# A change to a kernel

A Trainium2 kernel in raw Bass. Each change is traced through the code before it is run; then its result is given, and at the end why.

## The inputs

From the reference program:

~~~python
kernel_name = 'mk_seq_preln_d1_jaxref_r4_6e9f82'
~~~

The reference program's inputs, by name, type and shape:

~~~text
L0_attn_u: float32 [4, 2048, 256]
L0_attn_W_in: float32 [1024, 256]
L0_attn_b_in: float32 [1024]
L0_attn_W_x: float32 [48, 512]
L0_attn_b_x: float32 [48]
L0_attn_W_dt: float32 [512, 16]
L0_attn_b_dt: float32 [512]
L0_attn_A_log: float32 [512, 16]
L0_attn_D: float32 [512]
L0_attn_W_out: float32 [256, 512]
L0_attn_b_out: float32 [256]
L0_ffn_Wg: float32 [4, 256]
L0_ffn_bg: float32 [4]
L0_ffn_Wi: float32 [1024, 256]
L0_ffn_Wo: float32 [256, 1024]
L0_ffn_A: float32 [4, 4, 256]
L0_ffn_B: float32 [4, 1024, 4]
~~~

## The kernel

This version passes the check below. Parts that the changes do not touch are left out, as marked.

~~~python
from contextlib import ExitStack
import concourse.bass as bass
from concourse import mybir
F32 = mybir.dt.float32
F32R = mybir.dt.float32r
ALU = mybir.AluOpType
ACT = mybir.ActivationFunctionType
AX = mybir.AxisListType.X
P = 128
BATCH, SEQ, D = 4, 2048, 256
DI, NS, RANK = 512, 16, 16
FF, NE, LR = 1024, 4, 4
T = 512
NC = BATCH * SEQ // T
TT = T // P
KD = D // P
M = DI // P
J = P // 32
KG = NS // 4
STEPS = M * KG
UNITS = STEPS * J
NF = FF // P
NP = 2 * TT
EPS = 1e-5
BIG = 1e18
PE_SIDE = [
# ... lines 27 to 43 left out
ACT_SIDE = [
# ... lines 45 to 61 left out
DVE_SIDE = [
# ... lines 63 to 79 left out
POOL_SIDE = [
# ... lines 81 to 97 left out
SP_SIDE = [
# ... lines 99 to 115 left out
BANKS = 3
POOL_STEPS = [s for s in range(STEPS) if s % 3]
V_PAIRS = [(s, h) for s in range(STEPS) for h in range(2) if h == 0 or s not in POOL_STEPS]
BANK_JOBS = "ABCDEFGHIJTK"
LAST_H = 9
LOOP_FROM, LOOP_TO = 2, NC - 2
PHASE = {"pre": 0, "main": 1, "post": 2, "late": 3}
def split_table(table):
    rows = [[[x.strip() for x in part.split(",") if x.strip()] for part in row.split("|")] for row in table]
    return [row + [[]] * (J - len(row)) for row in rows]
SIDE = {"pe": split_table(PE_SIDE), "act": split_table(ACT_SIDE), "dve": split_table(DVE_SIDE),
        "pool": split_table(POOL_SIDE), "sp": split_table(SP_SIDE)}
def bank_jobs():
    return [x for row in SIDE["pe"] for part in row for x in part if x[0] in BANK_JOBS]
def place(engine, name):
    for s, row in enumerate(SIDE[engine]):
        for j, part in enumerate(row):
            for x in part:
                if x.startswith(name):
                    return J * s + j + UNITS * PHASE[x.split()[1]]
# ... lines 136 to 150 left out
def parts_of(c):
    got = set()
    if 0 <= c < NC:
        got.add("main")
    if c + 1 < NC:
        got.add("pre")
    if 0 <= c - 1 < NC:
        got.add("post")
    if 0 <= c - 2 < NC:
        got.add("late")
    return got
BANK = assign_banks()
AHEAD = {"pre": 1, "main": 0, "post": -1, "late": -2}
PE_PHASE = {x[:2]: x.split()[1] for x in bank_jobs()}
def used(name, c, ahead):
    def count(at):
        n = 0
        for body in range(-1, at + 1):
            for x in bank_jobs():
                if x.split()[1] in parts_of(body) and BANK[x[:2]] == BANK[name]:
                    n += 1
                if body == at and x[:2] == name:
                    break
        return n
    off = ahead - AHEAD[PE_PHASE[name]]
    if isinstance(c, int):
        return count(c + off)
    first, slope = count(LOOP_FROM + off), count(LOOP_FROM + 1 + off) - count(LOOP_FROM + off)
    assert all(count(x + off) == first + (x - LOOP_FROM) * slope for x in range(LOOP_FROM, LOOP_TO))
    return c * slope + (first - LOOP_FROM * slope)
def block_program(nc, u, w_in, b_in, w_x, b_x, w_dt, b_dt, a_log, d_skip, w_out, b_out, w_ga, b_g, w_i, w_o,
                  lora_b, ident_in, nsum_in, tri_in, out):
    with ExitStack() as ctx:
        def sb(name, shape, dt=F32):
            return ctx.enter_context(nc.sbuf_tensor(name, shape, dt))
        def sem(name):
            return ctx.enter_context(nc.semaphore(name))
        bc_dram = nc.dram_tensor("bc_scratch", (2, NS, T), F32, kind="Internal").ap()
        rep_dram = nc.dram_tensor("rep_scratch", (2, M, P, T), F32, kind="Internal").ap()
        w_in_sb = sb("w_in_sb", [P, KD, 2 * DI])
        w_x_sb = sb("w_x_sb", [P, M, P])
        w_dt_st = sb("w_dt_st", [P, DI], F32R)
        w_out_sb = sb("w_out_sb", [P, M, D])
        w_ga_sb = sb("w_ga_sb", [P, KD, NE + NE * LR])
        w_i_sb = sb("w_i_sb", [P, KD, FF])
        w_o_sb = sb("w_o_sb", [P, NF, D])
        lora_st = sb("lora_st", [P, FF], F32R)
        ident = sb("ident", [P, P])
        nsum = sb("nsum", [P, 32])
        tri = sb("tri", [P, TT, NE, NE])
        b_in_sb = sb("b_in_sb", [P, 2 * M])
# ... lines 202 to 213 left out
        dt_st = sb("dt_st", [P, T], F32R)
        z_dt = sb("z_dt", [P, 2, T])
        e_dt = sb("e_dt", [P, 2, T])
        z_gate = [sb(f"z_gate{i}", [P, T]) for i in range(2)]
        e_gate = sb("e_gate", [P, T])
        gated = [sb(f"gated{i}", [P, M, T]) for i in range(2)]
        b_rep = sb("b_rep", [P, KG, T])
        c_rep = sb("c_rep", [P, KG, T])
        dt_rep = [sb(f"dt_rep{i}", [P, J, T]) for i in range(2)]
        dx_rep = [sb(f"dx_rep{i}", [P, J, T]) for i in range(2)]
# ... lines 224 to 251 left out
        eq = sb("eq", [P, TT, NE, NE])
        sel = sb("sel", [P, 2, TT, NE])
        change = sb("change", [P, TT, NE])
        own2 = sb("own2", [P, TT, NE])
        wgt = [sb(f"wgt{i}", [P, 2, TT]) for i in range(2)]
        pk = sb("pk", [P, TT, 2, 2, 2, NE * LR])
        decay = ctx.enter_context(nc.psum_tensor("decay", [P, J, T], F32))
        y_ps = ctx.enter_context(nc.psum_tensor("y_ps", [P, T], F32))
        banks = [ctx.enter_context(nc.psum_tensor(f"bank{i}", [P, 512], F32)) for i in range(BANKS)]
        filled = [sem(f"filled{i}") for i in range(BANKS)]
        freed = [sem(f"freed{i}") for i in range(BANKS)]
        (w_first, w_later, zeroed, a_ready, raw_rounded, weights_split, xin_loaded, ln1_part, ln1_root, ln1_newton, xn_ready,
         dt_hi, exp_dt, log_dt, delta_ready, dx_ready, bc_stored, rep_stored, ln1_var, ln2_var, ln1_halved,
         ln2_halved) = (sem(n) for n in (
            "w_first", "w_later", "zeroed", "a_ready", "raw_rounded", "weights_split", "xin_loaded", "ln1_part", "ln1_root",
            "ln1_newton", "xn_ready", "dt_hi", "exp_dt", "log_dt", "delta_ready", "dx_ready",
            "bc_stored", "rep_stored", "ln1_var", "ln2_var", "ln1_halved", "ln2_halved"))
        rep_loaded = [sem(f"rep_loaded{i}") for i in range(2)]
        b_loaded = [sem(f"b_loaded{k}") for k in range(KG)]
        c_loaded = [sem(f"c_loaded{k}") for k in range(KG)]
        (decay_ready, input_ready, scan_done, state_kept, prod_vector, prod_pool, nsum_done, y_read, gated_ready,
         exp_z, clamp_z, log_z, sig_ready, silu_ready) = (sem(n) for n in (
            "decay_ready", "input_ready", "scan_done", "state_kept", "prod_vector", "prod_pool", "nsum_done", "y_read",
            "gated_ready", "exp_z", "clamp_z", "log_z", "sig_ready", "silu_ready"))
        (xr_loaded, ln2_part, ln2_root, ln2_newton, x2_ready, router, router_exp, r1_ready,
         z2_ready) = (sem(n) for n in (
            "xr_loaded", "ln2_part", "ln2_root", "ln2_newton", "x2_ready", "router", "router_exp",
            "r1_ready", "z2_ready"))
        sp_turn, dve_turn, last_sums = sem("sp_turn"), sem("dve_turn"), sem("last_sums")
        mask_step, second_step, weight_step = sem("mask_step"), sem("second_step"), sem("weight_step")
        weights_ready = sem("weights_ready")
        NEWTON_STEPS = 5
        def vector_products(c, s, h):
            return len(V_PAIRS) * c + V_PAIRS.index((s, h)) + 1
        def pool_products(c, s):
            return len(POOL_STEPS) * c + POOL_STEPS.index(s) + 1
        out_stored = [sem(f"out_stored{t}") for t in range(TT)]
        block = ctx.enter_context(nc.Block())
        def at_least(eng, s, value):
            if not (isinstance(value, int) and value <= 0):
                eng.wait_ge(s, value)
        def chunk_of(c, when):
            return c + AHEAD[when]
        def is_last(q):
            return isinstance(q, int) and q == NC - 1
        def odd_of(par, when):
            return (par + {"pre": 1, "main": 0, "post": 1, "late": 0}[when]) % 2
        def wait_filled(eng, name, c, when):
            eng.wait_ge(filled[BANK[name]], used(name, c, AHEAD[when]))
            return banks[BANK[name]], freed[BANK[name]]
        def wait_read(eng, c, when, letter, numbers, own=None):
            latest = {}
            for place_, job in enumerate(bank_jobs()):
                if job[0] == letter and int(job[1]) in numbers:
                    at = (-AHEAD[job.split()[1]], place_)
                    latest[BANK[job[:2]]] = max(latest.get(BANK[job[:2]], ((-9, 0), "")), (at, job[:2]))
            for b, (_, name) in latest.items():
                if b != own:
                    eng.wait_ge(freed[b], used(name, c, AHEAD[when]))
        def sweep(eng, body):
            for c in (-1, 0, 1):
                body(c, c % BATCH, parts_of(c))
            with eng.Fori(0, (NC - 4) // BATCH) as turn:
                for off in range(BATCH):
                    body(turn * BATCH + (2 + off), (2 + off) % BATCH, parts_of(2))
            for c in (NC - 2, NC - 1, NC, NC + 1):
                body(c, c % BATCH, parts_of(c))
        def side(engine, s, j, parts):
            for job in SIDE[engine][s][j]:
                if job.split()[1] in parts:
                    yield job[0], int(job[1]), job.split()[1], job
# ... lines 323 to 329 left out
        def wait_first(eng):
            eng.wait_ge(w_first, 16 * len(first_loads))
        def wait_later(eng):
            eng.wait_ge(w_later, 16 * len(later_loads))
        @block.sync
        def _(sp):
            sp.dma_start(xin[:], u[0].rearrange("(t p) d -> p t d", p=P)).then_inc(xin_loaded, 16)
            for dst, src in first_loads:
                sp.dma_start(dst, src).then_inc(w_first, 16)
            for dst, src in later_loads:
                sp.dma_start(dst, src).then_inc(w_later, 16)
            def load_rep(c, m):
                for kind, dst in enumerate((dt_rep, dx_rep)):
                    for n in range(4):
                        sp.dma_start(dst[m % 2][32 * n:32 * n + 32, :, :],
                                     rep_dram[kind, m].rearrange("(j d) t -> d j t", j=J)).then_inc(rep_loaded[m % 2], 16)
            def load_bc(which, k):
                dst, s = ((b_rep, b_loaded), (c_rep, c_loaded))[which]
                for n in range(4):
                    sp.dma_start(dst[32 * n:32 * n + 32, k, :],
                                 bc_dram[which, 4 * k + n:4 * k + n + 1, :].to_broadcast([32, T])).then_inc(s[k], 16)
            def waits(*needs):
                for s_, at in needs:
                    at_least(sp, s_, at)
                    if not isinstance(at, int):
                        sp.sem_inc(sp_turn, 1)
            def filled_by(name, c, ahead):
                return filled[BANK[name]], used(name, c, ahead)
            def read_by(name, c, ahead):
                return freed[BANK[name]], used(name, c, ahead)
            def store_rep(c, pair):
                back = [(rep_loaded[i], 256 * c - (128 if pair == 0 else 0)) for i in range(2)]
                waits(*back, (delta_ready, 2 * c + pair + 1), (dx_ready, 2 * c + pair + 1))
                for kind, src in enumerate((e_dt, z_dt)):
                    sp.dma_start(rep_dram[kind, 2 * pair:2 * pair + 2].rearrange("m p t -> p m t"),
                                 src[:]).then_inc(rep_stored, 16)
            def chunk_rows(dram, c):
                return dram[bass.ds(c, 1)]
            def store_out(t, when, job, c, par):
                dst = chunk_rows(out, chunk_of(c, when))
                waits(read_by(f"K{t}", c, AHEAD[when]))
                sp.dma_start(dst[:, t * P:(t + 1) * P, :].rearrange("o p d -> p (o d)"),
                             x1[odd_of(par, when)][:, t, :]).then_inc(out_stored[t], 16)
            def body(c, par, parts):
                def past(m):
                    return (decay_ready, UNITS * c + KG * J * m), (input_ready, STEPS * c + KG * m)
                def multiplied(at, s):
                    if s in POOL_STEPS:
                        return (prod_vector, vector_products(at, s, 0)), (prod_pool, pool_products(at, s))
                    return ((prod_vector, vector_products(at, s, 1)),)
                for s in range(STEPS):
                    m, k = divmod(s, KG)
                    if "main" in parts and s == 0:
                        if "post" in parts:
                            waits(*multiplied(c - 1, STEPS - 1))
                        load_bc(1, KG - 1)
                    if "main" in parts and k == 1 and m + 1 < M:
                        waits(*past(m), (rep_stored, 64 * c + 32 * (2 if m >= 1 else 1)))
                        load_rep(c, m + 1)
                    if "pre" in parts and s == 2 and (not isinstance(c, int) or c + 2 < NC):
                        src = chunk_rows(u, c + 2)
                        waits(filled_by("A1", c, 1))
                        sp.dma_start(xin[:], src.rearrange("o (t p) d -> p (o t) d", p=P)).then_inc(xin_loaded, 16)
                    if "main" in parts and s == 4:
                        store_rep(c, 1)
                    for _, t, when, job in side("sp", s, 0, parts):
                        store_out(t, when, job, c, par)
                    if "pre" in parts and s == 8:
                        back = [(x[kk], 64 * (c + 1)) for kk in range(KG) for x in (b_loaded, c_loaded)]
                        waits(read_by("C0", c, 1), *back)
                        sp.dma_start(bc_dram[0], dbc[16:32, :]).then_inc(bc_stored, 16)
                        sp.dma_start(bc_dram[1], dbc[48:64, :]).then_inc(bc_stored, 16)
                    if "main" in parts and s == 11:
                        src = chunk_rows(u, c)
                        if "post" in parts:
                            waits(filled_by("G1", c, -1))
                        sp.dma_start(xr[:], src.rearrange("o (t p) d -> p (o t) d", p=P)).then_inc(xr_loaded, 16)
                    if "pre" in parts and s == 13:
                        store_rep(c + 1, 0)
                        waits((rep_stored, 64 * (c + 1) + 32), *past(M - 1))
                        load_rep(c + 1, 0)
                    if "pre" in parts and s >= 12:
                        if s == 12:
                            waits((bc_stored, 32 * (c + 2)))
                        waits((input_ready, STEPS * c + s + 1))
                        load_bc(0, s - 12)
                        if s > 12:
                            if "main" in parts:
                                waits(*multiplied(c, s - 1))
                            load_bc(1, s - 13)
            sweep(sp, body)
            for t in range(TT):
                sp.wait_ge(out_stored[t], 16 * NC)
        @block.tensor
        def _(pe):
            wait_first(pe)
            def job_pe(letter, i, when, job, c, par):
                q, odd = chunk_of(c, when), odd_of(par, when)
                if letter == "S":
                    t, half = divmod(i, 2)
# ... lines 430 to 435 left out
                ps = banks[b]
                at_least(pe, freed[b], used(job[:2], c, AHEAD[when]) - 1)
                def needs(other, *numbers):
                    wait_read(pe, c, when, other, numbers, own=b)
                if letter in "AG":
                    pe.wait_ge(xn_ready if letter == "A" else x2_ready, TT * (q + 1))
                    src = xin if letter == "A" else xr
                    for t in range(TT):
# ... lines 444 to 512 left out
            def body(c, par, parts):
                if isinstance(c, int) and c == 0:
                    wait_later(pe)
                    pe.wait_ge(weights_split, 3)
                for s in range(STEPS):
                    for job in side("pe", s, 0, parts):
                        job_pe(*job, c, par)
                    if s >= 2 and "main" in parts:
                        sum_states(c, s - 2)
                    if s < 2 and "post" in parts:
                        sum_states(c - 1, STEPS - 2 + s)
                    for job in side("pe", s, 1, parts):
                        job_pe(*job, c, par)
            sweep(pe, body)
        @block.scalar
        def _(act):
# ... lines 529 to 535 left out
            def job_act(letter, i, when, job, c, par):
                q, odd = chunk_of(c, when), odd_of(par, when)
                big = not isinstance(q, int)
                if letter == "A":
                    ps, free = wait_filled(act, job[:2], c, when)
                    nc.scalar.copy(xn_t[odd][:, i, :], ps[:]).then_inc(free, 1)
                elif letter == "B":
                    at_least(act, y_read, M * (q - 2) + i + 1 if big or q >= 2 else 0)
                    at_least(act, dx_ready, 2 * (q - 1) if big or q >= 2 else 0)
                    ps, free = wait_filled(act, job[:2], c, when)
                    nc.scalar.activation(x_t[odd][:, i, :], ps[:], ACT.Identity, bias=b_in_sb[:, i:i + 1]).then_inc(free, 1)
                elif letter == "C":
                    at_least(act, bc_stored, 32 * q)
                    ps, _ = wait_filled(act, job[:2], c, when)
                    nc.scalar.activation(dbc[:], ps[:], ACT.Identity, bias=b_x_sb[:, 0:1])
                    nc.scalar.activation(dt_st[:], ps[:], ACT.Identity, bias=b_x_sb[:, 0:1]).then_inc(dt_hi, 1)
                elif letter == "D":
                    if i % 2 == 0:
                        at_least(act, rep_stored, 64 * q + 32 * (i // 2))
                    ps, free = wait_filled(act, job[:2], c, when)
                    nc.scalar.activation(z_dt[:, i % 2, :], ps[:], ACT.Relu, bias=b_dt_sb[:, i:i + 1])
                    nc.scalar.activation(e_dt[:, i % 2, :], ps[:], ACT.Abs, bias=b_dt_sb[:, i:i + 1]).then_inc(free, 1)
                elif letter == "L":
                    wait_read(act, c, when, "D", (2 * i, 2 * i + 1))
                    nc.scalar.activation(e_dt[:], e_dt[:], ACT.Exp, scale=-1.0).then_inc(exp_dt, 1)
                elif letter == "M":
                    act.wait_ge(exp_dt, 2 * q + i + 1)
                    nc.scalar.activation(e_dt[:], e_dt[:], ACT.Ln, bias=1.0).then_inc(log_dt, 1)
                elif letter == "E":
                    at_least(act, gated_ready, M * q + i - 1)
                    ps, _ = wait_filled(act, job[:2], c, when)
                    nc.scalar.activation(z_gate[i % 2][:], ps[:], ACT.Identity, bias=b_in_sb[:, M + i:M + i + 1])
                    nc.scalar.activation(ps[:], ps[:], ACT.Exp, scale=-1.0, bias=nb_z[:, i:i + 1]).then_inc(exp_z, 1)
                elif letter == "Z":
                    act.wait_ge(clamp_z, M * q + i + 1)
                    at_least(act, silu_ready, M * q + i)
                    b = BANK[f"E{i}"]
                    nc.scalar.activation(e_gate[:], banks[b][:], ACT.Ln).then_inc(freed[b], 1)
                    wait_read(act, c, when, "E", [i])
                    nc.scalar.activation(e_gate[:], e_gate[:], ACT.Exp, scale=-1.0).then_inc(sig_ready, 1)
                elif letter == "R":
                    ve, rs, var, root = (ve1, rs1, ln1_var, ln1_root) if i == 1 else (ve2, rs2, ln2_var, ln2_root)
                    act.wait_ge(var, q + 1)
                    nc.scalar.activation(rs[:], ve[:], ACT.Ln).then_inc(root, 1)
                    act.wait_ge(root, 2 * q + 1)
                    nc.scalar.activation(rs[:], rs[:], ACT.Exp, scale=-0.5).then_inc(root, 1)
                elif letter in "OQ":
                    src, dst, rs, nt, newton, done = ((xin, xin, rs1, nt1, ln1_newton, xn_ready) if letter == "O"
                                                      else (x1[odd], xr, rs2, nt2, ln2_newton, x2_ready))
                    act.wait_ge(newton, NEWTON_STEPS * (q + 1))
                    nc.scalar.activation(dst[:, i, :], src[:, i, :], ACT.Identity, scale=rs[:, i:i + 1],
# ... lines 587 to 597 left out
                elif letter == "J":
# ... lines 599 to 601 left out
                    if (i >= 2 or not isinstance(q, int) or q >= 1) and BANK[before] != BANK[job[:2]]:
                        act.wait_ge(filled[BANK[before]], used(before, c, AHEAD[when] - (i < 2)))
                    ps, _ = wait_filled(act, job[:2], c, when)
                    nc.scalar.activation(r1[i % 2][:], ps[:], ACT.Relu, scale=wgt[odd][:, 0, i // 2:i // 2 + 1]).then_inc(r1_ready, 1)
# ... lines 606 to 610 left out
                elif letter == "T":
                    product = f"K{(i // 2 - 1) % TT}"
                    if (i >= 2 or not isinstance(q, int) or q >= 1) and BANK[product] != BANK[job[:2]]:
                        act.wait_ge(filled[BANK[product]], used(product, c, AHEAD[when] - (i < 2)))
                    ps, free = wait_filled(act, job[:2], c, when)
                    nc.scalar.copy(r_t[:, 4 * (i % 2):4 * (i % 2) + 4, :].rearrange("p f t -> p (f t)"), ps[:]).then_inc(free, 1)
            def body(c, par, parts):
                for s in range(STEPS):
                    m, k = divmod(s, KG)
                    for j in range(J):
                        if j in (0, 2) and s >= 1 and "main" in parts:
                            keep_state(c, par % BATCH, s - 1, j // 2)
                        if j in (0, 2) and s == 0 and "post" in parts:
                            keep_state(c - 1, (par - 1) % BATCH, STEPS - 1, j // 2)
                        if "main" in parts:
                            if j == 0 and k == 0:
                                act.wait_ge(rep_loaded[m % 2], 256 * c + 128 * (m // 2 + 1))
                            if j in (0, 2):
                                at_least(act, state_kept, 2 * (STEPS * c + s) - 1 + j // 2)
                            nc.scalar.activation(decay[:, j, :], dt_rep[m % 2][:, j, :], ACT.Exp,
                                                 scale=a_sb[:, J * s + j:J * s + j + 1]).then_inc(decay_ready, 1)
                        for job in side("act", s, j, parts):
                            job_act(*job, c, par)
            def keep_state(c, b, s, h):
                js = slice(2 * h, 2 * h + 2)
                if h == 1 and s in POOL_STEPS:
                    act.wait_ge(scan_done, UNITS * c + J * (s + 1))
                    last = hs[s % 4][:, js, T - 1]
                else:
                    act.wait_ge(prod_vector, vector_products(c, s, h))
                    last = decay[:, js, T - 1]
                nc.scalar.copy(state[:, b, J * s + 2 * h:J * s + 2 * h + 2], last).then_inc(state_kept, 1)
            sweep(act, body)
        @block.vector
        def _(dve):
            v = nc.vector
            v.memset(state[:], 0.0)
            for n, value in enumerate((EPS, -0.5, 1.5, -1.0)):
                last = v.memset(consts[:, n], value)
            last.then_inc(zeroed, 1)
            def split_weights(st, raw, done):
                v.tensor_copy(st[:], raw).then_inc(raw_rounded, 1)
                dve.wait_ge(raw_rounded, done)
                for lo in (32, 96):
                    last = v.tensor_tensor(st[lo:lo + 32], raw[lo:lo + 32], st[lo:lo + 32].bitcast(F32), ALU.subtract)
                last.then_inc(weights_split, 1)
            def split_lora(st, raw, done):
                for choice in range(2):
                    half = slice(64 * choice, 64 * choice + 64)
                    last = v.tensor_copy(st[half], raw[half, choice])
                last.then_inc(raw_rounded, 1)
                dve.wait_ge(raw_rounded, done)
                for choice in range(2):
                    rest = slice(64 * choice + 32, 64 * choice + 64)
                    last = v.tensor_tensor(st[rest], raw[rest, choice], st[rest].bitcast(F32), ALU.subtract)
                last.then_inc(weights_split, 1)
            def stats(i, q, src, st, mv, part):
                if i == 0:
                    for t in range(TT):
                        last = v.bn_stats(st[:, t, :], src[:, t, :])
                else:
                    dve.wait_ge(part, 2 * q + 1)
                    dve.sem_inc(dve_turn, 1)
                    for t in range(TT):
                        last = v.bn_aggr(mv[:, t, :], st[:, t, :])
                last.then_inc(part, 1)
            def job_dve(letter, i, when, job, c, par):
                q, odd = chunk_of(c, when), odd_of(par, when)
                if letter == "N":
                    if i == 0:
                        dve.wait_ge(xin_loaded, 16 * (q + 1))
                    stats(i, q, xin, st1, mv1, ln1_part)
                elif letter == "P":
                    if i == 0:
                        wait_read(dve, c, when, "F", range(TT))
                    stats(i, q, x1[odd], st2, mv2, ln2_part)
                elif letter == "C":
                    dve.wait_ge(dt_hi, q + 1)
                    b = BANK[job[:2]]
                    v.scalar_tensor_tensor(out=dt_st[64:128], in0=banks[b][64:128], scalar=b_x_sb[64:128, 0:1],
                                           in1=dt_st[64:128].bitcast(F32), op0=ALU.add,
                                           op1=ALU.subtract).then_inc(freed[b], 1)
                elif letter == "W":
                    dve.wait_ge(exp_z, M * q + i + 1)
                    b = BANK[f"E{i}"]
                    v.tensor_scalar(banks[b][:], banks[b][:], BIG, 1.0, ALU.min, ALU.add).then_inc(clamp_z, 1)
                elif letter == "Y":
                    dve.wait_ge(nsum_done, STEPS * q + KG * (i + 1))
                    v.scalar_tensor_tensor(out=gated[odd][:, i, :], in0=x_t[odd][:, i, :], scalar=d_sb[:, i:i + 1],
                                           in1=y_ps[:], op0=ALU.mult, op1=ALU.add).then_inc(y_read, 1)
                elif letter == "F":
                    if i == 0:
                        dve.wait_ge(xr_loaded, 16 * (q + 1))
                    at_least(dve, out_stored[i], 16 * (q - 1))
                    ps, free = wait_filled(dve, job[:2], c, when)
                    v.tensor_tensor(x1[odd][:, i, :], ps[:, 0:D], xr[:, i, :], ALU.add).then_inc(free, 1)
                elif letter == "K":
                    ps, free = wait_filled(dve, job[:2], c, when)
                    v.tensor_tensor(x1[odd][:, i, :], ps[:, 0:D], x1[odd][:, i, :], ALU.add).then_inc(free, 1)
                elif letter == "H":
# ... lines 711 to 713 left out
            def route(i, c, when, q):
# ... lines 715 to 724 left out
                if i == 0:
                    dve.wait_ge(filled[b], used("H0", c, AHEAD[when]))
                    v.tensor_tensor(lg[:], z[:, :, 0:NE], b_g_sb[:], ALU.add)
                    last = v.tensor_tensor(lgp, z[:, :, 0:NE], b_g_sb[:], ALU.add)
                else:
                    dve.wait_ge(mask_step, LAST_H * q + i)
                if i == 1:
                    v.tensor_reduce(mx[:], lg[:], AX, ALU.max)
# ... lines 733 to 746 left out
                elif i == 6:
                    v.tensor_tensor(own2[:], lgp, sel[:, 1], ALU.mult)
                    v.scalar_tensor_tensor(out=change[:], in0=rank, scalar=1.0, in1=sel[:, 0], op0=ALU.is_equal,
                                           op1=ALU.subtract)
                    last = v.tensor_tensor(msk[:, :, 0], low, sel[:, 0].unsqueeze(3).to_broadcast([P, TT, NE, LR]), ALU.mult)
                elif i == 7:
                    v.tensor_reduce(second, own2[:], AX, ALU.add)
                    last = v.tensor_tensor(msk[:, :, 1], low, change[:].unsqueeze(3).to_broadcast([P, TT, NE, LR]), ALU.mult)
                elif i >= 8:
                    flat = ps[:, 256:384].rearrange("p (t w) -> p t w", w=NE * LR)
                    both = [P, 2 * TT, 2, NE * LR]
                    parts_ = pk[:].rearrange("p t a b c w -> p (t a) b c w")
                    if i == 8:
                        v.tensor_tensor(lm[:, :, NE], second, mx[:], ALU.subtract).then_inc(router, 1)
                        last = v.tensor_copy(parts_[:, :, :, 0].bitcast(F32R), flat.unsqueeze(2).to_broadcast(both))
                    else:
                        last = v.tensor_tensor(parts_[:, :, :, 1], flat.unsqueeze(2).to_broadcast(both), parts_[:, :, :, 0],
                                               ALU.subtract)
                last.then_inc(freed[b] if i == LAST_H else mask_step, 1)
            def weigh_choices(i, q, odd):
                if i == 0:
                    dve.wait_ge(router_exp, q + 1)
                    v.tensor_reduce(sm[:], pexp[:, :, 0:NE], AX, ALU.add).then_inc(weight_step, 1)
                else:
                    dve.wait_ge(weight_step, q + 1)
                    v.reciprocal(wgt[odd][:, 0], sm[:]).then_inc(second_step, 1)
            def times_c(c, s, h):
                if (s, h) not in V_PAIRS:
                    return
                k, js = s % KG, slice(2 * h, 2 * h + 2)
                dve.wait_ge(scan_done, UNITS * c + J * s + 2 * h + 2)
                if s < KG and h == 0:
                    dve.wait_ge(c_loaded[k], 64 * (c + 1))
                v.tensor_tensor(hs[s % 4][:, js, :], decay[:, js, :], c_rep[:, k, :].unsqueeze(1).to_broadcast([P, 2, T]),
                                ALU.mult).then_inc(prod_vector, 1)
            def scan(c, b, s, j):
                if j == 0:
                    dve.wait_ge(input_ready, STEPS * c + s + 1)
                dve.wait_ge(decay_ready, UNITS * c + J * s + j + 1)
                kept = j >= 2 and s in POOL_STEPS
                n = J * s + j
                v.tensor_tensor_scan(hs[s % 4][:, j, :] if kept else decay[:, j, :], decay[:, j, :], hs[s % 4][:, j, :],
                                     state[:, b, n:n + 1], ALU.mult, ALU.add).then_inc(scan_done, 1)
            def body(c, par, parts):
                for s in range(STEPS):
                    if "main" not in parts and "pre" in parts and s == 2:
                        wait_first(dve)
                        split_weights(w_dt_st, hs[1][:, 0, :], 1)
                    for j in range(J):
                        if "main" in parts:
                            scan(c, par % BATCH, s, j)
                            if j == 0 and s >= 1:
                                times_c(c, s - 1, 1)
                            elif j == 2:
                                times_c(c, s, 0)
                        if j == 0 and s == 0 and "post" in parts:
                            times_c(c - 1, STEPS - 1, 1)
                        for job in side("dve", s, j, parts):
                            job_dve(*job, c, par)
                if "main" not in parts and "pre" in parts:
                    wait_later(dve)
                    v.tensor_scalar(ones[:], ident[:], 0.0, 1.0, ALU.mult, ALU.add)
                    split_weights(b_out_st, raw_b_out, 2)
                    split_lora(lora_st, raw_lora, 3)
            sweep(dve, body)
        @block.gpsimd
        def _(pool):
            wait_later(pool)
            def job_pool(letter, i, when, job, c, par):
                q, odd = chunk_of(c, when), odd_of(par, when)
                g = nc.gpsimd
                if letter == "U":
                    pool.wait_ge(delta_ready, 2 * q + i + 1)
                    g.tensor_tensor(z_dt[:], e_dt[:], x_t[odd][:, 2 * i:2 * i + 2, :], ALU.mult).then_inc(dx_ready, 1)
                elif letter == "S":
                    pool.wait_ge(sig_ready, M * q + i + 1)
                    g.tensor_tensor(z_gate[i % 2][:], z_gate[i % 2][:], e_gate[:], ALU.mult).then_inc(silu_ready, 1)
                elif letter == "G":
                    pool.wait_ge(y_read, M * q + i + 1)
                    pool.wait_ge(silu_ready, M * q + i + 1)
                    g.tensor_tensor(gated[odd][:, i, :], gated[odd][:, i, :], z_gate[i % 2][:], ALU.mult).then_inc(gated_ready, 1)
                elif letter == "R" and is_last(q):
                    wait_read(pool, c, when, "J", [i])
                    g.tensor_tensor(r1[i % 2][:], r1[i % 2][:], r2[i % 2][:], ALU.add).then_inc(last_sums, 1)
                elif letter == "A":
                    var, mv, ve, nw, part, halved = ((ln1_var, mv1, ve1, nw1, ln1_part, ln1_halved) if i == 1
                                                     else (ln2_var, mv2, ve2, nw2, ln2_part, ln2_halved))
                    pool.wait_ge(part, 2 * (q + 1))
                    g.tensor_tensor(ve[:], mv[:, :, 1], consts[:, 0], ALU.add).then_inc(var, 1)
                    g.tensor_tensor(nw[:, 4], mv[:, :, 0], consts[:, 3], ALU.mult)
                    pool.wait_ge(var, q + 1)
                    g.tensor_tensor(nw[:, 3], ve[:], consts[:, 1], ALU.mult).then_inc(halved, 1)
                elif letter == "O":
                    rs, nt, nw, root, newton, halved = ((rs1, nt1, nw1, ln1_root, ln1_newton, ln1_halved) if i == 1
                                                        else (rs2, nt2, nw2, ln2_root, ln2_newton, ln2_halved))
                    pool.wait_ge(root, 2 * (q + 1))
                    g.tensor_tensor(nw[:, 0], rs[:], rs[:], ALU.mult).then_inc(newton, 1)
                    pool.wait_ge(newton, NEWTON_STEPS * q + 1)
                    pool.wait_ge(halved, q + 1)
                    g.tensor_tensor(nw[:, 1], nw[:, 0], nw[:, 3], ALU.mult).then_inc(newton, 1)
                    pool.wait_ge(newton, NEWTON_STEPS * q + 2)
                    g.tensor_tensor(nw[:, 2], nw[:, 1], consts[:, 2], ALU.add).then_inc(newton, 1)
                    pool.wait_ge(newton, NEWTON_STEPS * q + 3)
                    g.tensor_tensor(rs[:], rs[:], nw[:, 2], ALU.mult).then_inc(newton, 1)
                    pool.wait_ge(newton, NEWTON_STEPS * q + 4)
                    g.tensor_tensor(nt[:], nw[:, 4], rs[:], ALU.mult).then_inc(newton, 1)
                elif letter == "W":
                    pool.wait_ge(second_step, q + 1)
                    g.tensor_tensor(wgt[odd][:, 1], pexp[:, :, NE], wgt[odd][:, 0], ALU.mult).then_inc(weights_ready, 1)
                elif letter == "V":
                    pool.wait_ge(log_dt, 2 * q + i + 1)
                    g.tensor_tensor(e_dt[:], e_dt[:], z_dt[:], ALU.add).then_inc(delta_ready, 1)
            def times_b(c, par, s):
                m, k = divmod(s, KG)
                if k == 0:
                    pool.wait_ge(rep_loaded[m % 2], 256 * c + 128 * (m // 2 + 1))
                if m == 0:
                    pool.wait_ge(b_loaded[k], 64 * (c + 1))
                at_least(pool, nsum_done, STEPS * c + s - 3)
                nc.gpsimd.tensor_tensor(hs[s % 4][:], dx_rep[m % 2][:], b_rep[:, k, :].unsqueeze(1).to_broadcast([P, J, T]),
                                        ALU.mult).then_inc(input_ready, 1)
            def times_c(c, s):
                if s not in POOL_STEPS:
                    return
                k = s % KG
                pool.wait_ge(scan_done, UNITS * c + J * (s + 1))
                pool.wait_ge(state_kept, 2 * (STEPS * c + s + 1))
                if s < KG:
                    pool.wait_ge(c_loaded[k], 64 * (c + 1))
                nc.gpsimd.tensor_tensor(hs[s % 4][:, 2:4, :], hs[s % 4][:, 2:4, :],
                                        c_rep[:, k, :].unsqueeze(1).to_broadcast([P, 2, T]), ALU.mult).then_inc(prod_pool, 1)
            def body(c, par, parts):
                for s in range(STEPS):
                    if "main" in parts:
                        if s + 1 < STEPS:
                            times_b(c, par, s + 1)
                        elif "pre" in parts:
                            times_b(c + 1, par, 0)
                        if s >= 1:
                            times_c(c, s - 1)
                    if s == 0 and "post" in parts:
                        times_c(c - 1, STEPS - 1)
                    for job in side("pool", s, 0, parts):
                        job_pool(*job, c, par)
                if "main" not in parts and "pre" in parts:
                    times_b(0, par, 0)
            sweep(pool, body)
def kernel(**inputs):
    import numpy as _np
# ... lines 896 to 900 left out
    def blocks(a):
        return a.reshape(-1, P, a.shape[-1]).transpose(1, 0, 2)
# ... lines 903 to 920 left out
    arrays = dict(
# ... lines 922 to 925 left out
        lora_b=lora, ident_in=_np.eye(P, dtype=f32), nsum_in=_np.tile(_np.eye(32, dtype=f32), (4, 1)), tri_in=tri)
    nc = _bacc.Bacc("TRN2", target_bir_lowering=False, num_devices=1, dynamic_dma_scratch_size=2048)
    ins, args = {}, {}
    for name, a in arrays.items():
        ins[f"in_{name}"] = _np.ascontiguousarray(a)
        args[name] = nc.dram_tensor(f"in_{name}", a.shape, _mybir.dt.from_np(a.dtype), kind="ExternalInput").ap()
    out = nc.dram_tensor("out_x", (NC, T, D), _mybir.dt.from_np(_np.dtype(f32)), kind="ExternalOutput").ap()
# ... lines 933 to 937 left out
~~~

## The check

Each version is built for the chip and then run in the instruction-level simulator with its race detector on. The run must end, and the outputs must be finite and agree with the reference within bounds. A version can fail by a data race, a semaphore race, a deadlock, NaN or inf, wrong values, a read of memory that it has not written, or a refusal by the build. The simulator fills memory that was never written with NaN and refuses most reads of bytes that still belong to an earlier tile. The race detector takes semaphore waits and drains, with what follows from them, as order. Queue order serves between TensorE's matmuls and transposes, except in the row-tile case below; on another engine it does not order a compute instruction's write after an earlier compute instruction's read, whatever the distance. It also counts as data races, when nothing orders them, two engines on one PSUM bank and 32-partition quadrant, reads included; two matmuls from different row tiles of one tiling mode into one bank and quadrant; and two Pool instructions in which different Q7 cores both read or both write the same 16 partitions, the cores being counted from each operand's start partition. A wait on an engine's compute instruction covers its earlier compute instructions. Most reads of SBUF or PSUM bytes last written under another tensor's name are refused, padding included.

## Change 1, to the kernel above

~~~diff
--- before.py
+++ after.py
@@ -186,7 +186,7 @@
         def sem(name):
             return ctx.enter_context(nc.semaphore(name))
         bc_dram = nc.dram_tensor("bc_scratch", (2, NS, T), F32, kind="Internal").ap()
-        rep_dram = nc.dram_tensor("rep_scratch", (2, M, P, T), F32, kind="Internal").ap()
+        rep_dram = nc.dram_tensor("rep_scratch", (2, M, 32, J, T), F32, kind="Internal").ap()
         w_in_sb = sb("w_in_sb", [P, KD, 2 * DI])
         w_x_sb = sb("w_x_sb", [P, M, P])
         w_dt_st = sb("w_dt_st", [P, DI], F32R)
@@ -261,12 +261,14 @@
         filled = [sem(f"filled{i}") for i in range(BANKS)]
         freed = [sem(f"freed{i}") for i in range(BANKS)]
         (w_first, w_later, zeroed, a_ready, raw_rounded, weights_split, xin_loaded, ln1_part, ln1_root, ln1_newton, xn_ready,
-         dt_hi, exp_dt, log_dt, delta_ready, dx_ready, bc_stored, rep_stored, ln1_var, ln2_var, ln1_halved,
+         dt_hi, exp_dt, log_dt, delta_ready, dx_ready, bc_stored, ln1_var, ln2_var, ln1_halved,
          ln2_halved) = (sem(n) for n in (
             "w_first", "w_later", "zeroed", "a_ready", "raw_rounded", "weights_split", "xin_loaded", "ln1_part", "ln1_root",
             "ln1_newton", "xn_ready", "dt_hi", "exp_dt", "log_dt", "delta_ready", "dx_ready",
-            "bc_stored", "rep_stored", "ln1_var", "ln2_var", "ln1_halved", "ln2_halved"))
-        rep_loaded = [sem(f"rep_loaded{i}") for i in range(2)]
+            "bc_stored", "ln1_var", "ln2_var", "ln1_halved", "ln2_halved"))
+        rep_stored = [sem(f"rep_stored{m}") for m in range(M)]
+        dt_loaded = [sem(f"dt_loaded{i}") for i in range(2)]
+        dx_loaded = [sem(f"dx_loaded{i}") for i in range(2)]
         b_loaded = [sem(f"b_loaded{k}") for k in range(KG)]
         c_loaded = [sem(f"c_loaded{k}") for k in range(KG)]
         (decay_ready, input_ready, scan_done, state_kept, prod_vector, prod_pool, nsum_done, y_read, gated_ready,
@@ -339,15 +341,14 @@
             for dst, src in later_loads:
                 sp.dma_start(dst, src).then_inc(w_later, 16)
             def load_rep(c, m):
-                for kind, dst in enumerate((dt_rep, dx_rep)):
-                    for n in range(4):
-                        sp.dma_start(dst[m % 2][32 * n:32 * n + 32, :, :],
-                                     rep_dram[kind, m].rearrange("(j d) t -> d j t", j=J)).then_inc(rep_loaded[m % 2], 16)
+                for kind, dst, loaded in ((1, dx_rep, dx_loaded), (0, dt_rep, dt_loaded)):
+                    sp.dma_start(dst[m % 2][:],
+                                 rep_dram[kind, m].rearrange("d j t -> d (j t)").unsqueeze(0).to_broadcast(
+                                     [4, 32, J * T])).then_inc(loaded[m % 2], 16)
             def load_bc(which, k):
                 dst, s = ((b_rep, b_loaded), (c_rep, c_loaded))[which]
-                for n in range(4):
-                    sp.dma_start(dst[32 * n:32 * n + 32, k, :],
-                                 bc_dram[which, 4 * k + n:4 * k + n + 1, :].to_broadcast([32, T])).then_inc(s[k], 16)
+                sp.dma_start(dst[:, k, :],
+                             bc_dram[which, 4 * k:4 * k + 4, :].unsqueeze(1).to_broadcast([4, 32, T])).then_inc(s[k], 16)
             def waits(*needs):
                 for s_, at in needs:
                     at_least(sp, s_, at)
@@ -358,16 +359,17 @@
             def read_by(name, c, ahead):
                 return freed[BANK[name]], used(name, c, ahead)
             def store_rep(c, pair):
-                back = [(rep_loaded[i], 256 * c - (128 if pair == 0 else 0)) for i in range(2)]
+                back = [(loaded[i], 32 * c - (16 if pair == 0 else 0)) for loaded in (dt_loaded, dx_loaded) for i in range(2)]
                 waits(*back, (delta_ready, 2 * c + pair + 1), (dx_ready, 2 * c + pair + 1))
-                for kind, src in enumerate((e_dt, z_dt)):
-                    sp.dma_start(rep_dram[kind, 2 * pair:2 * pair + 2].rearrange("m p t -> p m t"),
-                                 src[:]).then_inc(rep_stored, 16)
+                for i in range(2):
+                    for kind, src in ((1, z_dt), (0, e_dt)):
+                        sp.dma_start(rep_dram[kind, 2 * pair + i].rearrange("d j t -> j d t"),
+                                     src[:, i, :]).then_inc(rep_stored[2 * pair + i], 16)
             def chunk_rows(dram, c):
                 return dram[bass.ds(c, 1)]
             def store_out(t, when, job, c, par):
                 dst = chunk_rows(out, chunk_of(c, when))
-                waits(read_by(f"K{t}", c, AHEAD[when]))
+                waits(read_by(f"K{t}", c, AHEAD[when]), (out_stored[t], 16 * chunk_of(c, when)))
                 sp.dma_start(dst[:, t * P:(t + 1) * P, :].rearrange("o p d -> p (o d)"),
                              x1[odd_of(par, when)][:, t, :]).then_inc(out_stored[t], 16)
             def body(c, par, parts):
@@ -384,7 +386,7 @@
                             waits(*multiplied(c - 1, STEPS - 1))
                         load_bc(1, KG - 1)
                     if "main" in parts and k == 1 and m + 1 < M:
-                        waits(*past(m), (rep_stored, 64 * c + 32 * (2 if m >= 1 else 1)))
+                        waits(*past(m), (rep_stored[m + 1], 32 * (c + 1)))
                         load_rep(c, m + 1)
                     if "pre" in parts and s == 2 and (not isinstance(c, int) or c + 2 < NC):
                         src = chunk_rows(u, c + 2)
@@ -395,7 +397,7 @@
                     for _, t, when, job in side("sp", s, 0, parts):
                         store_out(t, when, job, c, par)
                     if "pre" in parts and s == 8:
-                        back = [(x[kk], 64 * (c + 1)) for kk in range(KG) for x in (b_loaded, c_loaded)]
+                        back = [(x[kk], 16 * (c + 1)) for kk in range(KG) for x in (b_loaded, c_loaded)]
                         waits(read_by("C0", c, 1), *back)
                         sp.dma_start(bc_dram[0], dbc[16:32, :]).then_inc(bc_stored, 16)
                         sp.dma_start(bc_dram[1], dbc[48:64, :]).then_inc(bc_stored, 16)
@@ -406,7 +408,7 @@
                         sp.dma_start(xr[:], src.rearrange("o (t p) d -> p (o t) d", p=P)).then_inc(xr_loaded, 16)
                     if "pre" in parts and s == 13:
                         store_rep(c + 1, 0)
-                        waits((rep_stored, 64 * (c + 1) + 32), *past(M - 1))
+                        waits((rep_stored[0], 32 * (c + 2)), *past(M - 1))
                         load_rep(c + 1, 0)
                     if "pre" in parts and s >= 12:
                         if s == 12:
@@ -550,8 +552,7 @@
                     nc.scalar.activation(dbc[:], ps[:], ACT.Identity, bias=b_x_sb[:, 0:1])
                     nc.scalar.activation(dt_st[:], ps[:], ACT.Identity, bias=b_x_sb[:, 0:1]).then_inc(dt_hi, 1)
                 elif letter == "D":
-                    if i % 2 == 0:
-                        at_least(act, rep_stored, 64 * q + 32 * (i // 2))
+                    at_least(act, rep_stored[(i + 2) % M], 32 * (q + i // 2))
                     ps, free = wait_filled(act, job[:2], c, when)
                     nc.scalar.activation(z_dt[:, i % 2, :], ps[:], ACT.Relu, bias=b_dt_sb[:, i:i + 1])
                     nc.scalar.activation(e_dt[:, i % 2, :], ps[:], ACT.Abs, bias=b_dt_sb[:, i:i + 1]).then_inc(free, 1)
@@ -624,7 +625,7 @@
                             keep_state(c - 1, (par - 1) % BATCH, STEPS - 1, j // 2)
                         if "main" in parts:
                             if j == 0 and k == 0:
-                                act.wait_ge(rep_loaded[m % 2], 256 * c + 128 * (m // 2 + 1))
+                                act.wait_ge(dt_loaded[m % 2], 32 * c + 16 * (m // 2 + 1))
                             if j in (0, 2):
                                 at_least(act, state_kept, 2 * (STEPS * c + s) - 1 + j // 2)
                             nc.scalar.activation(decay[:, j, :], dt_rep[m % 2][:, j, :], ACT.Exp,
@@ -776,7 +777,7 @@
                 k, js = s % KG, slice(2 * h, 2 * h + 2)
                 dve.wait_ge(scan_done, UNITS * c + J * s + 2 * h + 2)
                 if s < KG and h == 0:
-                    dve.wait_ge(c_loaded[k], 64 * (c + 1))
+                    dve.wait_ge(c_loaded[k], 16 * (c + 1))
                 v.tensor_tensor(hs[s % 4][:, js, :], decay[:, js, :], c_rep[:, k, :].unsqueeze(1).to_broadcast([P, 2, T]),
                                 ALU.mult).then_inc(prod_vector, 1)
             def scan(c, b, s, j):
@@ -859,9 +860,9 @@
             def times_b(c, par, s):
                 m, k = divmod(s, KG)
                 if k == 0:
-                    pool.wait_ge(rep_loaded[m % 2], 256 * c + 128 * (m // 2 + 1))
+                    pool.wait_ge(dx_loaded[m % 2], 32 * c + 16 * (m // 2 + 1))
                 if m == 0:
-                    pool.wait_ge(b_loaded[k], 64 * (c + 1))
+                    pool.wait_ge(b_loaded[k], 16 * (c + 1))
                 at_least(pool, nsum_done, STEPS * c + s - 3)
                 nc.gpsimd.tensor_tensor(hs[s % 4][:], dx_rep[m % 2][:], b_rep[:, k, :].unsqueeze(1).to_broadcast([P, J, T]),
                                         ALU.mult).then_inc(input_ready, 1)
@@ -872,7 +873,7 @@
                 pool.wait_ge(scan_done, UNITS * c + J * (s + 1))
                 pool.wait_ge(state_kept, 2 * (STEPS * c + s + 1))
                 if s < KG:
-                    pool.wait_ge(c_loaded[k], 64 * (c + 1))
+                    pool.wait_ge(c_loaded[k], 16 * (c + 1))
                 nc.gpsimd.tensor_tensor(hs[s % 4][:, 2:4, :], hs[s % 4][:, 2:4, :],
                                         c_rep[:, k, :].unsqueeze(1).to_broadcast([P, 2, T]), ALU.mult).then_inc(prod_pool, 1)
             def body(c, par, parts):
~~~

### Trace

**Step 1. Hunks in order.**
- `rep_dram` becomes `(2, M, 32, J, T)`.
- `rep_stored` becomes M semaphores. `rep_loaded` splits into `dt_loaded[2]` and `dx_loaded[2]`.
- `load_rep`: two broadcast DMAs instead of eight. `load_bc`: one instead of four.
- `store_rep`: four DMAs by (i, kind), new waits.
- `store_out`: an added wait on `out_stored[t]`.
- SP waits before `load_rep` and before the `bc_dram` store are renumbered.
- ACT: job D waits per i, decay waits `dt_loaded`. DVE: `c_loaded` at 16(c+1). Pool: `dx_loaded`, `b_loaded`, `c_loaded` renumbered.

**Step 2. Does the new scratch layout carry the same values?** Before, partition 32n+d, slot j of `dt_rep` got scratch row 32j+d. Now the store writes `rep_dram[kind, m].rearrange("d j t -> j d t")`, a [4, 32, 512] view, from `src[:, i, :]`, [128, 512]. In flat order partition 32j+d goes to [d, j, :]. The load views [d, (j t)], broadcast to [4, 32, 2048], into `dt_rep[m % 2][:]`, [128, 4, 512]. Flat order gives partition 32n+d the row [d], hence slot j = source partition 32j+d. This is the old result. Kind 0 is still `e_dt` to `dt_rep`, kind 1 `z_dt` to `dx_rep`. Index `2 * pair + i` matches the old `2 * pair:2 * pair + 2` with m in the second axis.

**Step 3. `load_bc` values.** `bc_dram[which, 4k:4k+4, :]` is [4, 512], then [4, 1, 512], then [4, 32, 512]. Partition 32n+d gets row 4k+n, as the old loop over n did. Element counts agree: 128·512 on both sides.

**Step 4. Are the operands legal?** Each SBUF side, `dst[:, k, :]`, `dst[m % 2][:]` and `src[:, i, :]`, keeps partitions in dim 0 only, and the blocking into 4×32 lies on the DRAM side. The Trainium skill's DMA page advises exactly that placement, and lets a source repeat elements by broadcast. No destination names an element twice. Runs are 2 KiB or more, so descriptors per engine are far below 65,535. The slowest dim of 4 limits the engines to four, a matter of speed. The two sides have equal counts but, in `load_bc` and `store_rep`, unequal ranks; whether `dma_start` objects to that is not settled by a printed line, and remains a small residual risk.

**Step 5. Counts of `dt_loaded` and `dx_loaded`.** Each gets 16 per load, two loads per chunk and parity. For chunk 0: m=0 takes `[0]` to 16, m=2 to 32; m=1 takes `[1]` to 16, m=3 to 32. Waits `32c + 16(m//2+1)` give 16, 16, 32, 32. For c=5: 176, 176, 192, 192. For c=15: 496, 496, 512, 512. All agree.

Could a later load on the same semaphore meet the wait early? `load_rep(c, m+1)` comes after `past(m)`: decay_ready ≥ 64c+16m and input_ready ≥ 16c+4m. These mean that ACT and Pool finished m−1, the same parity, and those instructions stood behind their own waits on `dt_loaded` and `dx_loaded`. So one load of a parity is in flight at a time, and each threshold has one incrementer. The same two waits protect `dt_rep` and `dx_rep` from overwriting.

**Step 6. ACT now waits only for dt, Pool only for dx. Does anything lose cover?** Of `dt_rep` and `dx_rep`, ACT's decay reads only `dt_rep` and `times_b` only `dx_rep`, beside `b_rep`. Order inherited from earlier work comes through SP's waits before both loads, and both DMAs follow the same `waits(...)`. Nothing printed drops out.

**Step 7. `rep_stored[m]`.** Two DMAs of 16 per chunk, so 32(c+1) after chunk c. `load_rep(c, 1)` at s=1 waits `[1]` ≥ 32(c+1), from `store_rep(c, 0)` in body c−1. m=2 (s=5) and m=3 (s=9) wait `[2]`, `[3]` ≥ 32(c+1), from `store_rep(c, 1)` at s=4. At s=13, `[0]` ≥ 32(c+2) from the just-issued `store_rep(c+1, 0)`; at c=−1 that is 32. The two DMAs share a semaphore, but only full pairs are waited for. The next pair cannot start early: `store_rep` waits for loads that followed the full count.

**Step 8. Scratch overwrite.** Pair 1 of chunk c: all four load semaphores ≥ 32c, so the loads of m=2 and m=3 of chunk c−1 are over. Pair 0, called with c+1: 32(c+1)−16 = 32c+16, so loads of m=0 and m=1 of chunk c are over. At c+1=0 the value is −16 and `at_least` skips it, with no earlier reader. Closed by the `back` list, which names dt and dx both.

**Step 9. Job D overwriting `z_dt` and `e_dt`.** `rep_stored[(i + 2) % M]` at `32 * (q + i // 2)`:
- i=0: `[2]` ≥ 32q; i=1: `[3]` ≥ 32q, the previous chunk's pair 1, halves 0 and 1.
- i=2: `[0]` ≥ 32(q+1); i=3: `[1]` ≥ 32(q+1), this chunk's pair 0.

Each i writes only half i%2, which is the half that store read, both kinds counted. L and M rewrite the whole of `e_dt`, but L waits for both D jobs through `wait_read`, and those stood behind both waits. Pool's V and U follow through log_dt and delta_ready. Old Pool accesses precede the store through delta_ready and dx_ready. No gap is left.

**Step 10. b, c and `bc_scratch`.** Each `b_loaded[k]`, `c_loaded[k]` gets 16 per chunk. Before `dbc` is stored at s=8 of body c, b loads for chunk c came at s=12..15 of body c−1, c loads at 13..15 and at s=0. That gives 16(c+1), as waited; at c=−1 it is 0 and skipped. Consumers at DVE and Pool use 16(c+1). No 64 is left on these semaphores.

**Step 11. The added `out_stored` wait.** Chunk q waits for 16q, q earlier stores of the same t; at q=0 that is 0 and met at once. Those DMAs are already issued, so no cycle arises. F's `16 * (q - 1)` still stands for the store of chunk q−2, and the final 16·NC is unchanged.

**Step 12. Deadlock and resources.** The m=0 and m=1 stores are issued at one place, as before; D1 and D3 therefore wait for DMAs issued with those of D0 and D2. Semaphores grow from about 72 to 77, below the 256 on the core, of which some are reserved. The side tables are left out and not guessed at. Extra `sp_turn` increments, about eight per looped body, meet no printed wait.

**Step 13. Forecast.** No fault was found. The riskiest access is job D's overwrite of one half of `e_dt` and `z_dt` while the other half's store may be running; `at_least(act, rep_stored[(i + 2) % M], 32 * (q + i // 2))` closes it. The rank mismatch in the DMAs is the chief residual doubt. A pass is expected.

Verdict before the run: it passes the check (chance of passing: 85 in 100).

### Result

The version passed the check. It also gave the right result on a Trainium2 chip.

## Why change 1 passed

A near version failed with a semaphore race:

~~~text
SemaphoreRace: SP (I-86) waits for semaphore $123 rep_stored >= 32, which can be met by SP (I-81) (incremented it to 16), SP (I-82) (incremented it to 32) and also by SP (I-83) (incremented it to 48), SP (I-84) (incremented it to 64): on hardware the wait may pass after either.
~~~

From that version to this one (the hunks that bear on the fault; 4 others are left out):

~~~diff
--- before.py
+++ after.py
@@ -262,9 +262,10 @@
         freed = [sem(f"freed{i}") for i in range(BANKS)]
         (w_first, w_later, zeroed, a_ready, raw_rounded, weights_split, xin_loaded, ln1_part, ln1_root, ln1_newton, xn_ready,
-         dt_hi, exp_dt, log_dt, delta_ready, dx_ready, bc_stored, rep_stored, ln1_var, ln2_var, ln1_halved,
+         dt_hi, exp_dt, log_dt, delta_ready, dx_ready, bc_stored, ln1_var, ln2_var, ln1_halved,
          ln2_halved) = (sem(n) for n in (
             "w_first", "w_later", "zeroed", "a_ready", "raw_rounded", "weights_split", "xin_loaded", "ln1_part", "ln1_root",
             "ln1_newton", "xn_ready", "dt_hi", "exp_dt", "log_dt", "delta_ready", "dx_ready",
-            "bc_stored", "rep_stored", "ln1_var", "ln2_var", "ln1_halved", "ln2_halved"))
+            "bc_stored", "ln1_var", "ln2_var", "ln1_halved", "ln2_halved"))
+        rep_stored = [sem(f"rep_stored{m}") for m in range(M)]
         dt_loaded = [sem(f"dt_loaded{i}") for i in range(2)]
         dx_loaded = [sem(f"dx_loaded{i}") for i in range(2)]
@@ -361,13 +362,13 @@
                 back = [(loaded[i], 32 * c - (16 if pair == 0 else 0)) for loaded in (dt_loaded, dx_loaded) for i in range(2)]
                 waits(*back, (delta_ready, 2 * c + pair + 1), (dx_ready, 2 * c + pair + 1))
-                for kind, src in enumerate((e_dt, z_dt)):
-                    for i in range(2):
+                for i in range(2):
+                    for kind, src in ((1, z_dt), (0, e_dt)):
                         sp.dma_start(rep_dram[kind, 2 * pair + i].rearrange("d j t -> j d t"),
-                                     src[:, i, :]).then_inc(rep_stored, 16)
+                                     src[:, i, :]).then_inc(rep_stored[2 * pair + i], 16)
             def chunk_rows(dram, c):
                 return dram[bass.ds(c, 1)]
             def store_out(t, when, job, c, par):
                 dst = chunk_rows(out, chunk_of(c, when))
-                waits(read_by(f"K{t}", c, AHEAD[when]))
+                waits(read_by(f"K{t}", c, AHEAD[when]), (out_stored[t], 16 * chunk_of(c, when)))
                 sp.dma_start(dst[:, t * P:(t + 1) * P, :].rearrange("o p d -> p (o d)"),
                              x1[odd_of(par, when)][:, t, :]).then_inc(out_stored[t], 16)
@@ -386,5 +387,5 @@
                         load_bc(1, KG - 1)
                     if "main" in parts and k == 1 and m + 1 < M:
-                        waits(*past(m), (rep_stored, 64 * c + 32 * (2 if m >= 1 else 1)))
+                        waits(*past(m), (rep_stored[m + 1], 32 * (c + 1)))
                         load_rep(c, m + 1)
                     if "pre" in parts and s == 2 and (not isinstance(c, int) or c + 2 < NC):
@@ -408,5 +409,5 @@
                     if "pre" in parts and s == 13:
                         store_rep(c + 1, 0)
-                        waits((rep_stored, 64 * (c + 1) + 32), *past(M - 1))
+                        waits((rep_stored[0], 32 * (c + 2)), *past(M - 1))
                         load_rep(c + 1, 0)
                     if "pre" in parts and s >= 12:
@@ -552,6 +553,5 @@
                     nc.scalar.activation(dt_st[:], ps[:], ACT.Identity, bias=b_x_sb[:, 0:1]).then_inc(dt_hi, 1)
                 elif letter == "D":
-                    if i % 2 == 0:
-                        at_least(act, rep_stored, 64 * q + 32 * (i // 2))
+                    at_least(act, rep_stored[(i + 2) % M], 32 * (q + i // 2))
                     ps, free = wait_filled(act, job[:2], c, when)
                     nc.scalar.activation(z_dt[:, i % 2, :], ps[:], ACT.Relu, bias=b_dt_sb[:, i:i + 1])
~~~

The place most easily broken is the wait before `load_rep` in the window where a second pair of scratch stores is already in flight. `store_rep` now issues four DMAs per call, two per m. In the near version all four incremented one `rep_stored`, while the wait for the load kept its old threshold, `64 * (c + 1) + 32`, which is 32 at c = -1. The message shows it: SP (I-86) waits for `rep_stored >= 32`, and I-81 to I-84 carry the count to 16, 32, 48 and 64, so any two of the four can meet it. The DMA page gives the chip's side: two DMAs in flight on one semaphore fill each other's counts, and only the full increment means landed data.

Here `rep_stored[2 * pair + i]` gives each m its own semaphore, with exactly two increments of 16 per chunk. `waits((rep_stored[0], 32 * (c + 2)), *past(M - 1))` and `(rep_stored[m + 1], 32 * (c + 1))` therefore ask for the full pair. The next pair on that semaphore is held back by `back` in `store_rep`, which waits for loads issued after the full count. Job D's `rep_stored[(i + 2) % M]` at `32 * (q + i // 2)` covers the half it overwrites. The rule comes from the message and the DMA page.

The trace in hindsight. Step 7 decided it: two DMAs per semaphore and chunk, full pairs only, and a next pair held back by the load waits. Steps 5, 8, 9 and 10 recount correctly, with 16, 32, 176, 192, 496 and 512 for the load counts and -16 skipped at the first store. Step 12's semaphore count also agrees: one `rep_stored` became four and `rep_loaded[2]` became two pairs, five more. Step 4's doubt, whether `dma_start` takes sides of unequal rank, is settled: the version built and ran, in the simulator and on the chip. Step 12 left the side tables unread, and steps 9 and 11 lean on where those tables place jobs.

To carry over. When a DMA batch on one semaphore is split into more DMAs, recount each wait on it: a threshold must need every increment that is ordered neither after the wait nor after the increments it counts, or the DMAs waited for separately need separate semaphores.
